# A change to a kernel

A Trainium2 kernel in Tile for eight cores. Each change is traced through the code before it is run; then its result is given, and at the end why.

## The inputs

From the reference program:

~~~python
kernel_name = 'mk_xattn_ffn_d1_seqx_r4_675066'
~~~

The reference program's inputs, by name, type and shape, before any split over the cores:

~~~text
x: bfloat16 [8, 256, 512]
ctx_2048: bfloat16 [8, 256, 512]
L0_xattn_Wq: bfloat16 [512, 512]
L0_xattn_bq: bfloat16 [512]
L0_xattn_Wkv: bfloat16 [512, 1024]
L0_xattn_bkv: bfloat16 [1024]
L0_xattn_Wp: bfloat16 [512, 512]
L0_xattn_bp: bfloat16 [512]
L0_ffn_w_gating: bfloat16 [2, 512, 2048]
L0_ffn_w_linear: bfloat16 [2048, 512]
~~~

## The kernel

This version passes the check below.

~~~python
import math
import concourse.bass as bass
import concourse.masks as masks
from concourse import mybir
DT = mybir.dt
AF = mybir.ActivationFunctionType
ALU = mybir.AluOpType
AX = mybir.AxisListType
BF, F32, F16, I16, U16, U8 = DT.bfloat16, DT.float32, DT.float16, DT.int16, DT.uint16, DT.uint8
LN255 = math.log(255.0)
RND16 = float(2.0**30)
def input_shard_spec():
    c8 = ("core_a", "core_b", "hbm")
    return {
        "x": (c8, None, None),
        "ctx_2048": (c8, None, None),
        "L0_ffn_w_gating": (None, None, c8),
        "L0_ffn_w_linear": (c8, None),
    }
def kernel(tc, ins, outs):
    nc = tc.nc
    out = outs[0]
    x, ctx = ins["x"], ins["ctx_2048"]
    Wq, bq = ins["L0_xattn_Wq"], ins["L0_xattn_bq"]
    Wkv, bkv = ins["L0_xattn_Wkv"], ins["L0_xattn_bkv"]
    Wp, bp = ins["L0_xattn_Wp"], ins["L0_xattn_bp"]
    Wg, Wl = ins["L0_ffn_w_gating"], ins["L0_ffn_w_linear"]
    scale = 1.0 / math.sqrt(32.0)
    with (
        tc.sbuf_pool(name="const", bufs=1) as cp,
        tc.sbuf_pool(name="work", bufs=2) as wp,
        tc.sbuf_pool(name="pp", bufs=3) as p3,
        tc.psum_pool(name="ps", bufs=1) as pp,
    ):
        def ps_s(shape, dtype=F32):
            return pp.tile(shape, dtype, name="ps_s", tag="s", bufs=3)
        def ps_t(shape, dtype=F32):
            return pp.tile(shape, dtype, name="ps_t", tag="t", bufs=1)
        def ps_o(shape, dtype=F32):
            return pp.tile(shape, dtype, name="ps_o", tag="o", bufs=1)
        ctx_sb = cp.tile([128, 2, 512], BF, name="ctx_sb")
        x_sb = cp.tile([128, 2, 512], BF, name="x_sb")
        wk_sb = cp.tile([128, 4, 512], BF, name="wk_sb")
        wv_sb = cp.tile([128, 4, 512], BF, name="wv_sb")
        wq_sb = cp.tile([128, 4, 512], BF, name="wq_sb")
        wp_sb = cp.tile([128, 4, 512], BF, name="wp_sb")
        bkv_sb = cp.tile([1, 1024], BF, name="bkv_sb")
        bq_sb = cp.tile([1, 512], BF, name="bq_sb")
        bp_sb = cp.tile([1, 512], BF, name="bp_sb")
        wgr = cp.tile([128, 2, 4, 256], BF, name="wgr")
        wlr = cp.tile([128, 2, 512], BF, name="wlr")
        nc.sync.dma_start(out=ctx_sb[:], in_=ctx[0].rearrange("(t p) c -> p t c", p=128))
        nc.scalar.dma_start(out=wk_sb[:], in_=Wkv[:, 0:512].rearrange("(a p) c -> p a c", p=128))
        nc.sync.dma_start(out=bkv_sb[:], in_=bkv[None, :])
        nc.sync.dma_start(out=x_sb[:], in_=x[0].rearrange("(t p) c -> p t c", p=128))
        nc.scalar.dma_start(out=wv_sb[:], in_=Wkv[:, 512:1024].rearrange("(a p) c -> p a c", p=128))
        nc.sync.dma_start(out=bq_sb[:], in_=bq[None, :])
        nc.sync.dma_start(out=wq_sb[:], in_=Wq[:, :].rearrange("(a p) c -> p a c", p=128))
        nc.sync.dma_start(out=wp_sb[:], in_=Wp[:, :].rearrange("(a p) c -> p a c", p=128))
        nc.sync.dma_start(out=bp_sb[:], in_=bp[None, :])
        nc.sync.dma_start(out=wgr[:, 0], in_=Wg[0].rearrange("(a p) f -> p a f", p=128))
        nc.sync.dma_start(out=wgr[:, 1], in_=Wg[1].rearrange("(a p) f -> p a f", p=128))
        nc.sync.dma_start(out=wlr[:], in_=Wl[:, :].rearrange("(b p) c -> p b c", p=128))
        idb = cp.tile([128, 128], BF, name="idb")
        masks.make_identity(nc, idb[:])
        idf = cp.tile([128, 128], F32, name="idf")
        masks.make_identity(nc, idf[:])
        ones = cp.tile([1, 256], BF, name="ones")
        nc.vector.memset(ones[:], 1.0)
        mhalf = cp.tile([128, 1], F32, name="mhalf")
        nc.vector.memset(mhalf[:], -0.5)
        qz = cp.tile([128, 4, 4, 256], BF, name="qz")
        nc.vector.memset(qz[:].rearrange("p a b c -> p (a b c)").bitcast(DT.uint32), 0)
        kt = [cp.tile([128, 8, 256], BF, name=f"kt{g}") for g in range(4)]
        vall = cp.tile([128, 8, 2, 512], BF, name="vall")
        vmx_all = cp.tile([128, 8, 4], F32, name="vmx_all")
        wg_all = cp.tile([128, 8, 2048], BF, name="wg_all")
        wl_all = cp.tile([128, 8, 1024], BF, name="wl_all")
        y_all = [cp.tile([128, 8, 512], BF, name=f"y_all{i}") for i in range(2)]
        with tc.collective(
            replica_groups=[list(range(8))],
            shared_outs=[t[:] for t in (*kt, vall, vmx_all, wg_all, wl_all, *y_all)],
            sems=10,
        ) as cc:
            def bcast(dst, src, k):
                inc = cc.remote_dma_broadcast_einops(dst, src, remote_sem=cc.sems[k], repeat="R p f -> S p R f")
                cc.wait_inc(cc.sems[k], inc, acquire=[dst])
            def transpose_tok(src_sb, name):
                dst = cp.tile([128, 4, 256], BF, name=name)
                pt = ps_s([128, 4, 256], BF)
                for t in range(2):
                    for a in range(4):
                        nc.tensor.transpose(pt[:, a, t * 128:(t + 1) * 128], src_sb[:, t, a * 128:(a + 1) * 128], idb[:])
                nc.scalar.copy(dst[:, 0:2], pt[:, 0:2])
                nc.vector.tensor_copy(dst[:, 2:4], pt[:, 2:4])
                return dst
            def proj_tok(aT, w_sb, b_ap, t):
                pt = ps_s([128, 512])
                for a in range(4):
                    nc.tensor.matmul(pt[:], lhsT=aT[:, a, t * 128:(t + 1) * 128], rhs=w_sb[:, a, :], start=(a == 0), stop=False)
                nc.tensor.matmul(pt[:], lhsT=ones[:, 0:128], rhs=b_ap, start=False, stop=True)
                return pt
            def quant_heads(pt, deq, pre, sign):
                mx = wp.tile([128, 16], F32, name="mx")
                nc.vector.tensor_reduce(out=mx[:], in_=pt[:].rearrange("p (h d) -> p h d", d=32), axis=AX.X, op=ALU.max, apply_absolute_value=True)
                s = wp.tile([128, 16], F32, name="s")
                nc.vector.tensor_scalar(out=s[:], in0=mx[:], scalar1=pre / 127.0, scalar2=1e-8, op0=ALU.mult, op1=ALU.max)
                r = wp.tile([128, 16], F32, name="r")
                nc.vector.reciprocal(r[:], s[:])
                if pre != 1.0:
                    nc.vector.tensor_scalar(out=r[:], in0=r[:], scalar1=pre, scalar2=None, op0=ALU.mult)
                if sign != 1.0:
                    nc.vector.tensor_scalar(out=s[:], in0=s[:], scalar1=sign, scalar2=None, op0=ALU.mult)
                qi = wp.tile([128, 512], I16, name="qi")
                nc.vector.tensor_tensor(
                    out=qi[:].rearrange("p (h d) -> p h d", d=32), in0=pt[:].rearrange("p (h d) -> p h d", d=32),
                    in1=r[:].unsqueeze(2).to_broadcast([128, 16, 32]), op=ALU.mult)
                nc.vector.tensor_tensor(
                    out=deq.rearrange("p (h d) -> p h d", d=32), in0=qi[:].rearrange("p (h d) -> p h d", d=32),
                    in1=s[:].unsqueeze(2).to_broadcast([128, 16, 32]), op=ALU.mult)
            ctxT = transpose_tok(ctx_sb, "ctxT")
            kd = cp.tile([128, 2, 512], BF, name="kd")
            for t in range(2):
                quant_heads(proj_tok(ctxT, wk_sb, bkv_sb[:, 0:512], t), kd[:, t, :], 1.0, 1.0)
            ktl = cp.tile([128, 4, 256], BF, name="ktl")
            pk = ps_s([128, 4, 256], BF)
            for g in range(4):
                for t in range(2):
                    nc.tensor.transpose(pk[:, g, t * 128:(t + 1) * 128], kd[:, t, g * 128:(g + 1) * 128], idb[:])
            nc.scalar.copy(ktl[:, 0:2], pk[:, 0:2])
            nc.vector.tensor_copy(ktl[:, 2:4], pk[:, 2:4])
            pv = ps_s([128, 4, 256])
            for g in range(4):
                for a in range(4):
                    nc.tensor.matmul(pv[:, g, :], lhsT=wv_sb[:, a, g * 128:(g + 1) * 128], rhs=ctxT[:, a, :], start=(a == 0), stop=False)
                nc.tensor.matmul(pv[:, g, :], lhsT=bkv_sb[:, 512 + g * 128:512 + (g + 1) * 128], rhs=ones[:, 0:256], start=False, stop=True)
            vmx = cp.tile([128, 4], F32, name="vmx")
            nc.vector.tensor_reduce(out=vmx[:], in_=pv[:], axis=AX.X, op=ALU.max, apply_absolute_value=True)
            bcast(kt[0][:], ktl[:, 0], 0)
            bcast(vmx_all[:], vmx[:], 4)
            bcast(kt[1][:], ktl[:, 1], 1)
            def ln_stats(src):
                st = wp.tile([128, 6], F32, name="st")
                nc.vector.bn_stats(out=st[:], in_=src)
                mv = wp.tile([128, 2], F32, name="mv")
                nc.vector.bn_aggr(out=mv[:], in_=st[:])
                ve = wp.tile([128, 1], F32, name="ve")
                nc.vector.tensor_scalar(out=ve[:], in0=mv[:, 1:2], scalar1=1e-5, scalar2=None, op0=ALU.add)
                rs = wp.tile([128, 1], F32, name="rs")
                nc.gpsimd.tensor_tensor(out=rs[:], in0=ve[:], in1=mhalf[:], op=ALU.pow)
                return mv, rs
            xn = cp.tile([128, 2, 512], BF, name="xn")
            for t in range(2):
                mv, rs = ln_stats(x_sb[:, t, :])
                nc.vector.tensor_scalar(out=xn[:, t, :], in0=x_sb[:, t, :], scalar1=mv[:, 0:1], scalar2=rs[:], op0=ALU.subtract, op1=ALU.mult)
            xT = transpose_tok(xn, "xT")
            qd = cp.tile([128, 2, 512], BF, name="qd")
            for t in range(2):
                quant_heads(proj_tok(xT, wq_sb, bq_sb[:], t), qd[:, t, :], scale, -1.0)
            pq = ps_s([128, 4, 256], BF)
            for g in range(4):
                for t in range(2):
                    nc.tensor.transpose(pq[:, g, t * 128:(t + 1) * 128], qd[:, t, g * 128:(g + 1) * 128], idb[:])
            for j in range(4):
                eng = nc.scalar.copy if j % 2 else nc.vector.tensor_copy
                eng(qz[32 * j:32 * j + 32, :, j, :], pq[32 * j:32 * j + 32, :, :])
            vm = cp.tile([128, 4], F32, name="vm")
            nc.vector.tensor_reduce(out=vm[:], in_=vmx_all[:].rearrange("p r g -> p g r"), axis=AX.X, op=ALU.max)
            vs = cp.tile([128, 4], F32, name="vs")
            nc.vector.tensor_scalar(out=vs[:], in0=vm[:], scalar1=1.0 / 127.0, scalar2=1e-8, op0=ALU.mult, op1=ALU.max)
            vr = cp.tile([128, 4], F32, name="vr")
            nc.vector.reciprocal(vr[:], vs[:])
            vi = cp.tile([128, 4, 256], I16, name="vi")
            vd = cp.tile([128, 4, 256], BF, name="vd")
            for g in range(4):
                nc.scalar.activation(out=vi[:, g], in_=pv[:, g], func=AF.Copy, scale=vr[:, g:g + 1])
            for g in range(4):
                nc.vector.tensor_scalar(out=vd[:, g], in0=vi[:, g], scalar1=vs[:, g:g + 1], scalar2=None, op0=ALU.mult)
            pvt = ps_t([128, 2, 512], BF)
            for t in range(2):
                for g in range(4):
                    nc.tensor.transpose(pvt[:, t, g * 128:(g + 1) * 128], vd[:, g, t * 128:(t + 1) * 128], idb[:])
            vl = cp.tile([128, 2, 512], BF, name="vl")
            nc.scalar.copy(vl[:], pvt[:])
            bcast(vall[:].rearrange("p r t c -> p r (t c)"), vl[:].rearrange("p t c -> p (t c)"), 5)
            bcast(kt[2][:], ktl[:, 2], 2)
            bcast(kt[3][:], ktl[:, 3], 3)
            def e4m3(dst, src, pre=None):
                dh, du = dst.bitcast(F16), dst.bitcast(U16)
                if pre is None:
                    nc.vector.tensor_scalar(out=dh, in0=src, scalar1=2.0**-8, scalar2=None, op0=ALU.mult)
                else:
                    pre(dh)
                nc.vector.tensor_scalar(out=du, in0=du, scalar1=RND16, scalar2=-RND16, op0=ALU.add, op1=ALU.add)
                nc.vector.tensor_scalar(out=dst, in0=dh, scalar1=2.0**8, scalar2=None, op0=ALU.mult)
            wgf, wlf = wgr[:].rearrange("p u a f -> p (u a f)"), wlr[:].rearrange("p b c -> p (b c)")
            e4m3(wgf, wgf)
            e4m3(wlf, wlf)
            bcast(wg_all[:], wgf, 6)
            bcast(wl_all[:], wlf, 7)
            wga = wg_all[:].rearrange("p r (u a f) -> p r u a f", u=2, a=4)
            wla = wl_all[:].rearrange("p r (b c) -> p r b c", b=2)
            for t in range(2):
                o_ps = ps_o([128, 512])
                den = wp.tile([128, 16, 2], F32, name="den")
                for h in range(16):
                    g, j = divmod(h, 4)
                    sh = []
                    pm = p3.tile([128, 2], F32, name="pm")
                    for half in range(2):
                        s_ps = ps_s([128, 1024])
                        for c in range(2):
                            r0 = half * 4 + c * 2
                            nc.tensor.matmul(s_ps[:, c * 512:(c + 1) * 512], lhsT=qz[:, g, j, t * 128:(t + 1) * 128],
                                             rhs=kt[g][:, r0:r0 + 2, :].rearrange("p r k -> p (r k)"), start=True, stop=True)
                        nc.vector.tensor_reduce(out=pm[:, half:half + 1], in_=s_ps[:], axis=AX.X, op=ALU.min)
                        sh.append(s_ps)
                    bias = p3.tile([128, 1], F32, name="bias")
                    nc.vector.tensor_scalar(out=bias[:], in0=pm[:, 0:1], scalar1=pm[:, 1:2], scalar2=LN255, op0=ALU.min, op1=ALU.add)
                    pu = p3.tile([128, 2, 1024], U8, name="pu")
                    for half in range(2):
                        nc.scalar.activation(
                            out=pu[:, half].rearrange("p (k w b) -> p k b w", k=2, b=4),
                            in_=sh[half][:].rearrange("p (k b w) -> p k b w", k=2, b=4),
                            func=AF.Exp, scale=-1.0, bias=bias[:], accum_out=den[:, h, half:half + 1])
                    pt = ps_t([128, 512])
                    puf = pu[:].rearrange("p a k -> p (a k)").bitcast(F32)
                    for c in range(4):
                        nc.tensor.transpose(pt[:, c * 128:(c + 1) * 128], puf[:, c * 128:(c + 1) * 128], idf[:])
                    pw = p3.tile([128, 1024], U16, name="pw")
                    if h % 3 == 2:
                        nc.vector.tensor_copy(pw[:], pt[:].bitcast(U16))
                    else:
                        nc.scalar.copy(pw[:], pt[:].bitcast(U16))
                    pb = p3.tile([128, 4, 128, 4], BF, name="pb")
                    nc.gpsimd.tensor_copy(pb[:].rearrange("p c q b -> p (c q b)"), pw[:].bitcast(U8))
                    for c in range(4):
                        for b in range(4):
                            k = c * 4 + b
                            nc.tensor.matmul(o_ps[:, h * 32:(h + 1) * 32], lhsT=pb[:, c, :, b],
                                             rhs=vall[:, k // 2, k % 2, h * 32:(h + 1) * 32], start=(k == 0), stop=(k == 15))
                dt_ = wp.tile([128, 16], F32, name="dt_")
                nc.vector.tensor_tensor(out=dt_[:], in0=den[:, :, 0], in1=den[:, :, 1], op=ALU.add)
                rd = wp.tile([128, 16], F32, name="rd")
                nc.vector.reciprocal(rd[:], dt_[:])
                on = wp.tile([128, 512], BF, name="on")
                nc.vector.tensor_tensor(out=on[:].rearrange("p (h d) -> p h d", d=32), in0=o_ps[:].rearrange("p (h d) -> p h d", d=32),
                                        in1=rd[:].unsqueeze(2).to_broadcast([128, 16, 32]), op=ALU.mult)
                def tr4(src):
                    ptt = ps_t([128, 4, 128], BF)
                    for a in range(4):
                        nc.tensor.transpose(ptt[:, a], src[:, a * 128:(a + 1) * 128], idb[:])
                    dst = wp.tile([128, 4, 128], BF, name="tr4")
                    nc.vector.tensor_copy(dst[:], ptt[:])
                    return dst
                oT = tr4(on)
                ap_ = ps_t([128, 512])
                for a in range(4):
                    nc.tensor.matmul(ap_[:], lhsT=oT[:, a], rhs=wp_sb[:, a, :], start=(a == 0), stop=False)
                nc.tensor.matmul(ap_[:], lhsT=ones[:, 0:128], rhs=bp_sb[:], start=False, stop=True)
                x1 = wp.tile([128, 512], F32, name="x1")
                nc.vector.tensor_tensor(out=x1[:], in0=ap_[:], in1=x_sb[:, t, :], op=ALU.add)
                mv, rs = ln_stats(x1[:])
                rs8 = wp.tile([128, 1], F32, name="rs8")
                nc.vector.tensor_scalar(out=rs8[:], in0=rs[:], scalar1=2.0**-8, scalar2=None, op0=ALU.mult)
                xq = wp.tile([128, 512], BF, name="xq")
                e4m3(xq[:], None, pre=lambda dst: nc.vector.tensor_scalar(
                    out=dst, in0=x1[:], scalar1=mv[:, 0:1], scalar2=rs8[:], op0=ALU.subtract, op1=ALU.mult))
                x2T = tr4(xq)
                act = wp.tile([128, 16, 128], BF, name="act")
                for f4 in range(4):
                    gp = ps_s([128, 2, 4, 128])
                    for u in range(2):
                        for i in range(4):
                            f = f4 * 4 + i
                            for a in range(4):
                                nc.tensor.matmul(gp[:, u, i, :], lhsT=wga[:, f // 2, u, a, (f % 2) * 128:(f % 2) * 128 + 128],
                                                 rhs=x2T[:, a], start=(a == 0), stop=(a == 3))
                    gl = wp.tile([128, 512], BF, name="gl")
                    nc.scalar.activation(out=gl[:], in_=gp[:, 0].rearrange("p i q -> p (i q)"), func=AF.Gelu_apprx_tanh)
                    e4m3(act[:, f4 * 4:f4 * 4 + 4].rearrange("p i q -> p (i q)"), None, pre=lambda dst: nc.vector.scalar_tensor_tensor(
                        out=dst, in0=gp[:, 1].rearrange("p i q -> p (i q)"), scalar=2.0**-8, in1=gl[:], op0=ALU.mult, op1=ALU.mult))
                yp = ps_o([128, 512])
                for f in range(16):
                    nc.tensor.matmul(yp[:], lhsT=act[:, f], rhs=wla[:, f // 2, f % 2, :], start=(f == 0), stop=(f == 15))
                y = wp.tile([128, 512], BF, name="y")
                nc.vector.tensor_tensor(out=y[:], in0=yp[:], in1=x1[:], op=ALU.add)
                bcast(y_all[t][:], y[:], 8 + t)
                nc.sync.dma_start(out=out[:, t * 128:(t + 1) * 128, :].rearrange("r p c -> p r c"), in_=y_all[t][:])
~~~

## The check

Each version is built for the chip and then run in the instruction-level simulator with its race detector on. The run must end, and the outputs must be finite and agree with the reference within bounds. A version can fail by a data race, a semaphore race, a deadlock, NaN or inf, wrong values, a read of memory that it has not written, or a refusal by the build. The simulator fills memory that was never written with NaN and refuses most reads of bytes that still belong to an earlier tile. Tile gives a tile its slot at its first write; tiles of one tag take their slots in the order in which the code first writes them, while other ready work may be reordered; a deadlock over slots is found when the kernel is built. The race detector takes semaphore waits and drains, with what follows from them, as order. Queue order serves between TensorE's matmuls and transposes, except in the row-tile case below; on another engine it does not order a compute instruction's write after an earlier compute instruction's read, whatever the distance. It also counts as data races, when nothing orders them, two engines on one PSUM bank and 32-partition quadrant, reads included; two matmuls from different row tiles of one tiling mode into one bank and quadrant; and two Pool instructions in which different Q7 cores both read or both write the same 16 partitions, the cores being counted from each operand's start partition. A wait on an engine's compute instruction covers its earlier compute instructions. Most reads of SBUF or PSUM bytes last written under another tensor's name are refused, padding included.

## Change 1, to the kernel above

~~~diff
--- before.py
+++ after.py
@@ -7,6 +7,7 @@
 ALU = mybir.AluOpType
 AX = mybir.AxisListType
 BF, F32, F16, I16, U16, U8 = DT.bfloat16, DT.float32, DT.float16, DT.int16, DT.uint16, DT.uint8
+ET = mybir.EngineType
 LN255 = math.log(255.0)
 RND16 = float(2.0**30)
 def input_shard_spec():
@@ -30,14 +31,7 @@
         tc.sbuf_pool(name="const", bufs=1) as cp,
         tc.sbuf_pool(name="work", bufs=2) as wp,
         tc.sbuf_pool(name="pp", bufs=3) as p3,
-        tc.psum_pool(name="ps", bufs=1) as pp,
     ):
-        def ps_s(shape, dtype=F32):
-            return pp.tile(shape, dtype, name="ps_s", tag="s", bufs=3)
-        def ps_t(shape, dtype=F32):
-            return pp.tile(shape, dtype, name="ps_t", tag="t", bufs=1)
-        def ps_o(shape, dtype=F32):
-            return pp.tile(shape, dtype, name="ps_o", tag="o", bufs=1)
         ctx_sb = cp.tile([128, 2, 512], BF, name="ctx_sb")
         x_sb = cp.tile([128, 2, 512], BF, name="x_sb")
         wk_sb = cp.tile([128, 4, 512], BF, name="wk_sb")
@@ -52,19 +46,17 @@
         nc.sync.dma_start(out=ctx_sb[:], in_=ctx[0].rearrange("(t p) c -> p t c", p=128))
         nc.scalar.dma_start(out=wk_sb[:], in_=Wkv[:, 0:512].rearrange("(a p) c -> p a c", p=128))
         nc.sync.dma_start(out=bkv_sb[:], in_=bkv[None, :])
-        nc.sync.dma_start(out=x_sb[:], in_=x[0].rearrange("(t p) c -> p t c", p=128))
-        nc.scalar.dma_start(out=wv_sb[:], in_=Wkv[:, 512:1024].rearrange("(a p) c -> p a c", p=128))
+        nc.scalar.dma_start(out=x_sb[:], in_=x[0].rearrange("(t p) c -> p t c", p=128))
+        nc.sync.dma_start(out=wv_sb[:], in_=Wkv[:, 512:1024].rearrange("(a p) c -> p a c", p=128))
+        nc.scalar.dma_start(out=wq_sb[:], in_=Wq[:, :].rearrange("(a p) c -> p a c", p=128))
         nc.sync.dma_start(out=bq_sb[:], in_=bq[None, :])
-        nc.sync.dma_start(out=wq_sb[:], in_=Wq[:, :].rearrange("(a p) c -> p a c", p=128))
-        nc.sync.dma_start(out=wp_sb[:], in_=Wp[:, :].rearrange("(a p) c -> p a c", p=128))
-        nc.sync.dma_start(out=bp_sb[:], in_=bp[None, :])
         nc.sync.dma_start(out=wgr[:, 0], in_=Wg[0].rearrange("(a p) f -> p a f", p=128))
         nc.sync.dma_start(out=wgr[:, 1], in_=Wg[1].rearrange("(a p) f -> p a f", p=128))
         nc.sync.dma_start(out=wlr[:], in_=Wl[:, :].rearrange("(b p) c -> p b c", p=128))
+        nc.sync.dma_start(out=wp_sb[:], in_=Wp[:, :].rearrange("(a p) c -> p a c", p=128))
+        nc.sync.dma_start(out=bp_sb[:], in_=bp[None, :])
         idb = cp.tile([128, 128], BF, name="idb")
         masks.make_identity(nc, idb[:])
-        idf = cp.tile([128, 128], F32, name="idf")
-        masks.make_identity(nc, idf[:])
         ones = cp.tile([1, 256], BF, name="ones")
         nc.vector.memset(ones[:], 1.0)
         mhalf = cp.tile([128, 1], F32, name="mhalf")
@@ -82,63 +74,10 @@
             shared_outs=[t[:] for t in (*kt, vall, vmx_all, wg_all, wl_all, *y_all)],
             sems=10,
         ) as cc:
+            arrivals = []
             def bcast(dst, src, k):
                 inc = cc.remote_dma_broadcast_einops(dst, src, remote_sem=cc.sems[k], repeat="R p f -> S p R f")
-                cc.wait_inc(cc.sems[k], inc, acquire=[dst])
-            def transpose_tok(src_sb, name):
-                dst = cp.tile([128, 4, 256], BF, name=name)
-                pt = ps_s([128, 4, 256], BF)
-                for t in range(2):
-                    for a in range(4):
-                        nc.tensor.transpose(pt[:, a, t * 128:(t + 1) * 128], src_sb[:, t, a * 128:(a + 1) * 128], idb[:])
-                nc.scalar.copy(dst[:, 0:2], pt[:, 0:2])
-                nc.vector.tensor_copy(dst[:, 2:4], pt[:, 2:4])
-                return dst
-            def proj_tok(aT, w_sb, b_ap, t):
-                pt = ps_s([128, 512])
-                for a in range(4):
-                    nc.tensor.matmul(pt[:], lhsT=aT[:, a, t * 128:(t + 1) * 128], rhs=w_sb[:, a, :], start=(a == 0), stop=False)
-                nc.tensor.matmul(pt[:], lhsT=ones[:, 0:128], rhs=b_ap, start=False, stop=True)
-                return pt
-            def quant_heads(pt, deq, pre, sign):
-                mx = wp.tile([128, 16], F32, name="mx")
-                nc.vector.tensor_reduce(out=mx[:], in_=pt[:].rearrange("p (h d) -> p h d", d=32), axis=AX.X, op=ALU.max, apply_absolute_value=True)
-                s = wp.tile([128, 16], F32, name="s")
-                nc.vector.tensor_scalar(out=s[:], in0=mx[:], scalar1=pre / 127.0, scalar2=1e-8, op0=ALU.mult, op1=ALU.max)
-                r = wp.tile([128, 16], F32, name="r")
-                nc.vector.reciprocal(r[:], s[:])
-                if pre != 1.0:
-                    nc.vector.tensor_scalar(out=r[:], in0=r[:], scalar1=pre, scalar2=None, op0=ALU.mult)
-                if sign != 1.0:
-                    nc.vector.tensor_scalar(out=s[:], in0=s[:], scalar1=sign, scalar2=None, op0=ALU.mult)
-                qi = wp.tile([128, 512], I16, name="qi")
-                nc.vector.tensor_tensor(
-                    out=qi[:].rearrange("p (h d) -> p h d", d=32), in0=pt[:].rearrange("p (h d) -> p h d", d=32),
-                    in1=r[:].unsqueeze(2).to_broadcast([128, 16, 32]), op=ALU.mult)
-                nc.vector.tensor_tensor(
-                    out=deq.rearrange("p (h d) -> p h d", d=32), in0=qi[:].rearrange("p (h d) -> p h d", d=32),
-                    in1=s[:].unsqueeze(2).to_broadcast([128, 16, 32]), op=ALU.mult)
-            ctxT = transpose_tok(ctx_sb, "ctxT")
-            kd = cp.tile([128, 2, 512], BF, name="kd")
-            for t in range(2):
-                quant_heads(proj_tok(ctxT, wk_sb, bkv_sb[:, 0:512], t), kd[:, t, :], 1.0, 1.0)
-            ktl = cp.tile([128, 4, 256], BF, name="ktl")
-            pk = ps_s([128, 4, 256], BF)
-            for g in range(4):
-                for t in range(2):
-                    nc.tensor.transpose(pk[:, g, t * 128:(t + 1) * 128], kd[:, t, g * 128:(g + 1) * 128], idb[:])
-            nc.scalar.copy(ktl[:, 0:2], pk[:, 0:2])
-            nc.vector.tensor_copy(ktl[:, 2:4], pk[:, 2:4])
-            pv = ps_s([128, 4, 256])
-            for g in range(4):
-                for a in range(4):
-                    nc.tensor.matmul(pv[:, g, :], lhsT=wv_sb[:, a, g * 128:(g + 1) * 128], rhs=ctxT[:, a, :], start=(a == 0), stop=False)
-                nc.tensor.matmul(pv[:, g, :], lhsT=bkv_sb[:, 512 + g * 128:512 + (g + 1) * 128], rhs=ones[:, 0:256], start=False, stop=True)
-            vmx = cp.tile([128, 4], F32, name="vmx")
-            nc.vector.tensor_reduce(out=vmx[:], in_=pv[:], axis=AX.X, op=ALU.max, apply_absolute_value=True)
-            bcast(kt[0][:], ktl[:, 0], 0)
-            bcast(vmx_all[:], vmx[:], 4)
-            bcast(kt[1][:], ktl[:, 1], 1)
+                arrivals.append(cc.wait_inc(cc.sems[k], inc, acquire=[dst]))
             def ln_stats(src):
                 st = wp.tile([128, 6], F32, name="st")
                 nc.vector.bn_stats(out=st[:], in_=src)
@@ -149,42 +88,6 @@
                 rs = wp.tile([128, 1], F32, name="rs")
                 nc.gpsimd.tensor_tensor(out=rs[:], in0=ve[:], in1=mhalf[:], op=ALU.pow)
                 return mv, rs
-            xn = cp.tile([128, 2, 512], BF, name="xn")
-            for t in range(2):
-                mv, rs = ln_stats(x_sb[:, t, :])
-                nc.vector.tensor_scalar(out=xn[:, t, :], in0=x_sb[:, t, :], scalar1=mv[:, 0:1], scalar2=rs[:], op0=ALU.subtract, op1=ALU.mult)
-            xT = transpose_tok(xn, "xT")
-            qd = cp.tile([128, 2, 512], BF, name="qd")
-            for t in range(2):
-                quant_heads(proj_tok(xT, wq_sb, bq_sb[:], t), qd[:, t, :], scale, -1.0)
-            pq = ps_s([128, 4, 256], BF)
-            for g in range(4):
-                for t in range(2):
-                    nc.tensor.transpose(pq[:, g, t * 128:(t + 1) * 128], qd[:, t, g * 128:(g + 1) * 128], idb[:])
-            for j in range(4):
-                eng = nc.scalar.copy if j % 2 else nc.vector.tensor_copy
-                eng(qz[32 * j:32 * j + 32, :, j, :], pq[32 * j:32 * j + 32, :, :])
-            vm = cp.tile([128, 4], F32, name="vm")
-            nc.vector.tensor_reduce(out=vm[:], in_=vmx_all[:].rearrange("p r g -> p g r"), axis=AX.X, op=ALU.max)
-            vs = cp.tile([128, 4], F32, name="vs")
-            nc.vector.tensor_scalar(out=vs[:], in0=vm[:], scalar1=1.0 / 127.0, scalar2=1e-8, op0=ALU.mult, op1=ALU.max)
-            vr = cp.tile([128, 4], F32, name="vr")
-            nc.vector.reciprocal(vr[:], vs[:])
-            vi = cp.tile([128, 4, 256], I16, name="vi")
-            vd = cp.tile([128, 4, 256], BF, name="vd")
-            for g in range(4):
-                nc.scalar.activation(out=vi[:, g], in_=pv[:, g], func=AF.Copy, scale=vr[:, g:g + 1])
-            for g in range(4):
-                nc.vector.tensor_scalar(out=vd[:, g], in0=vi[:, g], scalar1=vs[:, g:g + 1], scalar2=None, op0=ALU.mult)
-            pvt = ps_t([128, 2, 512], BF)
-            for t in range(2):
-                for g in range(4):
-                    nc.tensor.transpose(pvt[:, t, g * 128:(g + 1) * 128], vd[:, g, t * 128:(t + 1) * 128], idb[:])
-            vl = cp.tile([128, 2, 512], BF, name="vl")
-            nc.scalar.copy(vl[:], pvt[:])
-            bcast(vall[:].rearrange("p r t c -> p r (t c)"), vl[:].rearrange("p t c -> p (t c)"), 5)
-            bcast(kt[2][:], ktl[:, 2], 2)
-            bcast(kt[3][:], ktl[:, 3], 3)
             def e4m3(dst, src, pre=None):
                 dh, du = dst.bitcast(F16), dst.bitcast(U16)
                 if pre is None:
@@ -193,97 +96,200 @@
                     pre(dh)
                 nc.vector.tensor_scalar(out=du, in0=du, scalar1=RND16, scalar2=-RND16, op0=ALU.add, op1=ALU.add)
                 nc.vector.tensor_scalar(out=dst, in0=dh, scalar1=2.0**8, scalar2=None, op0=ALU.mult)
-            wgf, wlf = wgr[:].rearrange("p u a f -> p (u a f)"), wlr[:].rearrange("p b c -> p (b c)")
-            e4m3(wgf, wgf)
-            e4m3(wlf, wlf)
-            bcast(wg_all[:], wgf, 6)
-            bcast(wl_all[:], wlf, 7)
+            with tc.psum_pool(name="pre", bufs=1) as pre:
+                def transpose_tok(src_sb, name):
+                    dst = cp.tile([128, 4, 256], BF, name=name)
+                    pt = pre.tile([128, 4, 256], BF, name="tr", tag="tr", bufs=2)
+                    for t in range(2):
+                        for a in range(4):
+                            nc.tensor.transpose(pt[:, a, t * 128:(t + 1) * 128], src_sb[:, t, a * 128:(a + 1) * 128], idb[:])
+                    nc.scalar.copy(dst[:], pt[:])
+                    return dst
+                def proj_tok(aT, w_sb, b_ap, t):
+                    pt = pre.tile([128, 512], F32, name="proj", tag="proj", bufs=2)
+                    for a in range(4):
+                        nc.tensor.matmul(pt[:], lhsT=aT[:, a, t * 128:(t + 1) * 128], rhs=w_sb[:, a, :], start=(a == 0), stop=False)
+                    nc.tensor.matmul(pt[:], lhsT=ones[:, 0:128], rhs=b_ap, start=False, stop=True)
+                    return pt
+                def quant_heads(pt, deq, pre_, sign):
+                    v3 = "p (h d) -> p h d"
+                    mx = wp.tile([128, 16], F32, name="mx")
+                    nc.vector.tensor_reduce(out=mx[:], in_=pt[:].rearrange(v3, d=32), axis=AX.X, op=ALU.max, apply_absolute_value=True)
+                    s = wp.tile([128, 16], F32, name="s")
+                    nc.vector.tensor_scalar(out=s[:], in0=mx[:], scalar1=1.0 / 127.0, scalar2=1e-8 / pre_, op0=ALU.mult, op1=ALU.max)
+                    r = wp.tile([128, 16], F32, name="r")
+                    nc.vector.reciprocal(r[:], s[:])
+                    if pre_ * sign != 1.0:
+                        nc.vector.tensor_scalar(out=s[:], in0=s[:], scalar1=sign * pre_, scalar2=None, op0=ALU.mult)
+                    qi = wp.tile([128, 512], I16, name="qi")
+                    nc.vector.tensor_tensor(out=qi[:].rearrange(v3, d=32), in0=pt[:].rearrange(v3, d=32),
+                                            in1=r[:].unsqueeze(2).to_broadcast([128, 16, 32]), op=ALU.mult)
+                    nc.vector.tensor_tensor(out=deq.rearrange(v3, d=32), in0=qi[:].rearrange(v3, d=32),
+                                            in1=s[:].unsqueeze(2).to_broadcast([128, 16, 32]), op=ALU.mult)
+                with tc.manual_schedule(engines={ET.PE, ET.DVE, ET.Activation}):
+                    ctxT = transpose_tok(ctx_sb, "ctxT")
+                    kd = cp.tile([128, 2, 512], BF, name="kd")
+                    pks = [proj_tok(ctxT, wk_sb, bkv_sb[:, 0:512], t) for t in range(2)]
+                    xn = cp.tile([128, 2, 512], BF, name="xn")
+                    for t in range(2):
+                        quant_heads(pks[t], kd[:, t, :], 1.0, 1.0)
+                    ktl = cp.tile([128, 4, 256], BF, name="ktl")
+                    pv = pre.tile([128, 4, 256], F32, name="pv")
+                    for g in range(4):
+                        for a in range(4):
+                            nc.tensor.matmul(pv[:, g, :], lhsT=wv_sb[:, a, g * 128:(g + 1) * 128], rhs=ctxT[:, a, :], start=(a == 0), stop=False)
+                        nc.tensor.matmul(pv[:, g, :], lhsT=bkv_sb[:, 512 + g * 128:512 + (g + 1) * 128], rhs=ones[:, 0:256], start=False, stop=True)
+                    pk = pre.tile([128, 4, 256], BF, name="tr", tag="tr", bufs=2)
+                    for t in range(2):
+                        for g in range(4):
+                            nc.tensor.transpose(pk[:, g, t * 128:(t + 1) * 128], kd[:, t, g * 128:(g + 1) * 128], idb[:])
+                    nc.scalar.copy(ktl[:], pk[:])
+                    vmx = cp.tile([128, 4], F32, name="vmx")
+                    nc.vector.tensor_reduce(out=vmx[:], in_=pv[:], axis=AX.X, op=ALU.max, apply_absolute_value=True)
+                    bcast(vmx_all[:], vmx[:], 4)
+                    bcast(kt[0][:], ktl[:, 0], 0)
+                    bcast(kt[1][:], ktl[:, 1], 1)
+                    bcast(kt[2][:], ktl[:, 2], 2)
+                    bcast(kt[3][:], ktl[:, 3], 3)
+                    for t in range(2):
+                        mv, rs = ln_stats(x_sb[:, t, :])
+                        nc.vector.tensor_scalar(out=xn[:, t, :], in0=x_sb[:, t, :], scalar1=mv[:, 0:1], scalar2=rs[:], op0=ALU.subtract, op1=ALU.mult)
+                    xT = transpose_tok(xn, "xT")
+                    qd = cp.tile([128, 2, 512], BF, name="qd")
+                    pqs = [proj_tok(xT, wq_sb, bq_sb[:], t) for t in range(2)]
+                    for t in range(2):
+                        quant_heads(pqs[t], qd[:, t, :], scale, -1.0)
+                    pq = pre.tile([128, 4, 256], BF, name="tr", tag="tr", bufs=2)
+                    for t in range(2):
+                        for g in range(4):
+                            nc.tensor.transpose(pq[:, g, t * 128:(t + 1) * 128], qd[:, t, g * 128:(g + 1) * 128], idb[:])
+                    for j in range(4):
+                        eng = nc.scalar.copy if j % 2 else nc.vector.tensor_copy
+                        eng(qz[32 * j:32 * j + 32, :, j, :], pq[32 * j:32 * j + 32, :, :])
+                    vm = cp.tile([128, 4], F32, name="vm")
+                    nc.vector.tensor_reduce(out=vm[:], in_=vmx_all[:].rearrange("p r g -> p g r"), axis=AX.X, op=ALU.max)
+                    vs = cp.tile([128, 4], F32, name="vs")
+                    nc.vector.tensor_scalar(out=vs[:], in0=vm[:], scalar1=1.0 / 127.0, scalar2=1e-8, op0=ALU.mult, op1=ALU.max)
+                    vr = cp.tile([128, 4], F32, name="vr")
+                    nc.vector.reciprocal(vr[:], vs[:])
+                    vi = cp.tile([128, 4, 256], I16, name="vi")
+                    vd = cp.tile([128, 4, 256], BF, name="vd")
+                    for g in range(4):
+                        nc.scalar.activation(out=vi[:, g], in_=pv[:, g], func=AF.Copy, scale=vr[:, g:g + 1])
+                    for g in range(4):
+                        nc.vector.tensor_scalar(out=vd[:, g], in0=vi[:, g], scalar1=vs[:, g:g + 1], scalar2=None, op0=ALU.mult)
+                    pvt = pre.tile([128, 2, 512], BF, name="tr", tag="tr", bufs=2)
+                    for t in range(2):
+                        for g in range(4):
+                            nc.tensor.transpose(pvt[:, t, g * 128:(g + 1) * 128], vd[:, g, t * 128:(t + 1) * 128], idb[:])
+                    vl = cp.tile([128, 2, 512], BF, name="vl")
+                    nc.scalar.copy(vl[:], pvt[:])
+                    bcast(vall[:].rearrange("p r t c -> p r (t c)"), vl[:].rearrange("p t c -> p (t c)"), 5)
+                    wgf, wlf = wgr[:].rearrange("p u a f -> p (u a f)"), wlr[:].rearrange("p b c -> p (b c)")
+                    e4m3(wgf, wgf)
+                    e4m3(wlf, wlf)
+                    bcast(wg_all[:], wgf, 6)
+                    bcast(wl_all[:], wlf, 7)
             wga = wg_all[:].rearrange("p r (u a f) -> p r u a f", u=2, a=4)
             wla = wl_all[:].rearrange("p r (b c) -> p r b c", b=2)
-            for t in range(2):
-                o_ps = ps_o([128, 512])
-                den = wp.tile([128, 16, 2], F32, name="den")
-                for h in range(16):
-                    g, j = divmod(h, 4)
-                    sh = []
-                    pm = p3.tile([128, 2], F32, name="pm")
-                    for half in range(2):
-                        s_ps = ps_s([128, 1024])
-                        for c in range(2):
-                            r0 = half * 4 + c * 2
-                            nc.tensor.matmul(s_ps[:, c * 512:(c + 1) * 512], lhsT=qz[:, g, j, t * 128:(t + 1) * 128],
-                                             rhs=kt[g][:, r0:r0 + 2, :].rearrange("p r k -> p (r k)"), start=True, stop=True)
-                        nc.vector.tensor_reduce(out=pm[:, half:half + 1], in_=s_ps[:], axis=AX.X, op=ALU.min)
-                        sh.append(s_ps)
-                    bias = p3.tile([128, 1], F32, name="bias")
-                    nc.vector.tensor_scalar(out=bias[:], in0=pm[:, 0:1], scalar1=pm[:, 1:2], scalar2=LN255, op0=ALU.min, op1=ALU.add)
-                    pu = p3.tile([128, 2, 1024], U8, name="pu")
-                    for half in range(2):
-                        nc.scalar.activation(
-                            out=pu[:, half].rearrange("p (k w b) -> p k b w", k=2, b=4),
-                            in_=sh[half][:].rearrange("p (k b w) -> p k b w", k=2, b=4),
-                            func=AF.Exp, scale=-1.0, bias=bias[:], accum_out=den[:, h, half:half + 1])
-                    pt = ps_t([128, 512])
-                    puf = pu[:].rearrange("p a k -> p (a k)").bitcast(F32)
-                    for c in range(4):
-                        nc.tensor.transpose(pt[:, c * 128:(c + 1) * 128], puf[:, c * 128:(c + 1) * 128], idf[:])
-                    pw = p3.tile([128, 1024], U16, name="pw")
-                    if h % 3 == 2:
-                        nc.vector.tensor_copy(pw[:], pt[:].bitcast(U16))
-                    else:
-                        nc.scalar.copy(pw[:], pt[:].bitcast(U16))
-                    pb = p3.tile([128, 4, 128, 4], BF, name="pb")
-                    nc.gpsimd.tensor_copy(pb[:].rearrange("p c q b -> p (c q b)"), pw[:].bitcast(U8))
-                    for c in range(4):
-                        for b in range(4):
-                            k = c * 4 + b
-                            nc.tensor.matmul(o_ps[:, h * 32:(h + 1) * 32], lhsT=pb[:, c, :, b],
+            with tc.psum_pool(name="att", bufs=1, reuse_waits="tile") as pp:
+                ring = pp.tile([128, 7, 512], F32, name="ring")
+                o_ps = pp.tile([128, 512], F32, name="o_ps")
+                nb = [0]
+                def banks(n, lim):
+                    r = [(nb[0] + i) % lim for i in range(n)]
+                    nb[0] = (nb[0] + n) % lim
+                    return r
+                for t in range(2):
+                    lim = 7
+                    den = wp.tile([128, 16, 4], F32, name="den")
+                    nc.gpsimd.memset(den[:], 0.0)
+                    for h in range(16):
+                        g, j = divmod(h, 4)
+                        bk = banks(4, lim)
+                        pm = p3.tile([128, 4], F32, name="pm")
+                        for c in range(4):
+                            nc.tensor.matmul(ring[:, bk[c], :], lhsT=qz[:, g, j, t * 128:(t + 1) * 128],
+                                             rhs=kt[g][:, 2 * c:2 * c + 2, :].rearrange("p r k -> p (r k)"), start=True, stop=True)
+                            nc.vector.tensor_reduce(out=pm[:, c:c + 1], in_=ring[:, bk[c], :], axis=AX.X, op=ALU.min)
+                        mn = p3.tile([128, 1], F32, name="mn")
+                        nc.vector.tensor_reduce(out=mn[:], in_=pm[:], axis=AX.X, op=ALU.min)
+                        bias = p3.tile([128, 1], F32, name="bias")
+                        nc.vector.tensor_scalar(out=bias[:], in0=mn[:], scalar1=LN255, scalar2=None, op0=ALU.add)
+                        pu = p3.tile([128, 8, 128, 2], U8, name="pu", bufs=6)
+                        pieces = [(0, 1), (1, 1), (2, 2)] if bk[3] == bk[2] + 1 else [(0, 1), (1, 2), (3, 1)]
+                        for c, n in pieces:
+                            nc.scalar.activation(
+                                out=pu[:, 2 * c:2 * (c + n)].rearrange("p r w b -> p r b w"),
+                                in_=ring[:, bk[c]:bk[c] + n, :].rearrange("p n (r b w) -> p (n r) b w", r=2, b=2),
+                                func=AF.Exp, scale=-1.0, bias=bias[:], accum_out=den[:, h, c:c + 1])
+                        pT = p3.tile([128, 8, 128], U16, name="pT")
+                        tr = nc.sync.dma_start(out=pT[:], in_=pu[:].rearrange("p r w b -> p (r w b)").bitcast(U16), transpose=True)
+                        if t == 0 and h == 0:
+                            for w in arrivals:
+                                tc.add_manual_dep(tr.ins, w.ins.name, mybir.DependencyInfo(mybir.DependencyClass.Sync, mybir.DependencyReason.DATA), reason="remote writes end before crossbar transposes")
+                        pb = p3.tile([128, 8, 128, 2], BF, name="pb")
+                        nc.gpsimd.tensor_copy(pb[:].rearrange("p r q b -> p (r q b)"), pT[:].rearrange("p r q -> p (r q)").bitcast(U8))
+                        for k in range(16):
+                            nc.tensor.matmul(o_ps[:, h * 32:(h + 1) * 32], lhsT=pb[:, k // 2, :, k % 2],
                                              rhs=vall[:, k // 2, k % 2, h * 32:(h + 1) * 32], start=(k == 0), stop=(k == 15))
-                dt_ = wp.tile([128, 16], F32, name="dt_")
-                nc.vector.tensor_tensor(out=dt_[:], in0=den[:, :, 0], in1=den[:, :, 1], op=ALU.add)
-                rd = wp.tile([128, 16], F32, name="rd")
-                nc.vector.reciprocal(rd[:], dt_[:])
-                on = wp.tile([128, 512], BF, name="on")
-                nc.vector.tensor_tensor(out=on[:].rearrange("p (h d) -> p h d", d=32), in0=o_ps[:].rearrange("p (h d) -> p h d", d=32),
-                                        in1=rd[:].unsqueeze(2).to_broadcast([128, 16, 32]), op=ALU.mult)
-                def tr4(src):
-                    ptt = ps_t([128, 4, 128], BF)
+                    dt_ = wp.tile([128, 16], F32, name="dt_")
+                    nc.vector.tensor_reduce(out=dt_[:], in_=den[:], axis=AX.X, op=ALU.add)
+                    rd = wp.tile([128, 16], F32, name="rd")
+                    nc.vector.reciprocal(rd[:], dt_[:])
+                    on = wp.tile([128, 512], BF, name="on")
+                    nc.vector.tensor_tensor(out=on[:].rearrange("p (h d) -> p h d", d=32), in0=o_ps[:].rearrange("p (h d) -> p h d", d=32),
+                                            in1=rd[:].unsqueeze(2).to_broadcast([128, 16, 32]), op=ALU.mult)
+                    def tr4(src):
+                        (b,) = banks(1, lim)
+                        ptt = ring[:, b, :].bitcast(BF)[:, 0:512].rearrange("p (a q) -> p a q", a=4)
+                        for a in range(4):
+                            nc.tensor.transpose(ptt[:, a], src[:, a * 128:(a + 1) * 128], idb[:])
+                        dst = wp.tile([128, 4, 128], BF, name="tr4")
+                        nc.vector.tensor_copy(dst[:], ptt)
+                        return dst
+                    oT = tr4(on)
+                    (b,) = banks(1, lim)
+                    ap_ = ring[:, b, :]
                     for a in range(4):
-                        nc.tensor.transpose(ptt[:, a], src[:, a * 128:(a + 1) * 128], idb[:])
-                    dst = wp.tile([128, 4, 128], BF, name="tr4")
-                    nc.vector.tensor_copy(dst[:], ptt[:])
-                    return dst
-                oT = tr4(on)
-                ap_ = ps_t([128, 512])
-                for a in range(4):
-                    nc.tensor.matmul(ap_[:], lhsT=oT[:, a], rhs=wp_sb[:, a, :], start=(a == 0), stop=False)
-                nc.tensor.matmul(ap_[:], lhsT=ones[:, 0:128], rhs=bp_sb[:], start=False, stop=True)
-                x1 = wp.tile([128, 512], F32, name="x1")
-                nc.vector.tensor_tensor(out=x1[:], in0=ap_[:], in1=x_sb[:, t, :], op=ALU.add)
-                mv, rs = ln_stats(x1[:])
-                rs8 = wp.tile([128, 1], F32, name="rs8")
-                nc.vector.tensor_scalar(out=rs8[:], in0=rs[:], scalar1=2.0**-8, scalar2=None, op0=ALU.mult)
-                xq = wp.tile([128, 512], BF, name="xq")
-                e4m3(xq[:], None, pre=lambda dst: nc.vector.tensor_scalar(
-                    out=dst, in0=x1[:], scalar1=mv[:, 0:1], scalar2=rs8[:], op0=ALU.subtract, op1=ALU.mult))
-                x2T = tr4(xq)
-                act = wp.tile([128, 16, 128], BF, name="act")
-                for f4 in range(4):
-                    gp = ps_s([128, 2, 4, 128])
-                    for u in range(2):
+                        nc.tensor.matmul(ap_, lhsT=oT[:, a], rhs=wp_sb[:, a, :], start=(a == 0), stop=False)
+                    nc.tensor.matmul(ap_, lhsT=ones[:, 0:128], rhs=bp_sb[:], start=False, stop=True)
+                    x1 = wp.tile([128, 512], F32, name="x1")
+                    nc.vector.tensor_tensor(out=x1[:], in0=ap_, in1=x_sb[:, t, :], op=ALU.add)
+                    mv, rs = ln_stats(x1[:])
+                    rs8 = wp.tile([128, 1], F32, name="rs8")
+                    nc.vector.tensor_scalar(out=rs8[:], in0=rs[:], scalar1=2.0**-8, scalar2=None, op0=ALU.mult)
+                    xq = wp.tile([128, 512], BF, name="xq")
+                    e4m3(xq[:], None, pre=lambda dst: nc.vector.tensor_scalar(
+                        out=dst, in0=x1[:], scalar1=mv[:, 0:1], scalar2=rs8[:], op0=ALU.subtract, op1=ALU.mult))
+                    x2T = tr4(xq)
+                    gsb = wp.tile([128, 2048], BF, name="gsb", bufs=1)
+                    act = wp.tile([128, 16, 128], BF, name="act", bufs=1)
+                    def hidden(u, f4):
+                        (b,) = banks(1, lim)
+                        gp = ring[:, b, :]
                         for i in range(4):
                             f = f4 * 4 + i
                             for a in range(4):
-                                nc.tensor.matmul(gp[:, u, i, :], lhsT=wga[:, f // 2, u, a, (f % 2) * 128:(f % 2) * 128 + 128],
+                                nc.tensor.matmul(gp[:, i * 128:(i + 1) * 128], lhsT=wga[:, f // 2, u, a, (f % 2) * 128:(f % 2) * 128 + 128],
                                                  rhs=x2T[:, a], start=(a == 0), stop=(a == 3))
-                    gl = wp.tile([128, 512], BF, name="gl")
-                    nc.scalar.activation(out=gl[:], in_=gp[:, 0].rearrange("p i q -> p (i q)"), func=AF.Gelu_apprx_tanh)
-                    e4m3(act[:, f4 * 4:f4 * 4 + 4].rearrange("p i q -> p (i q)"), None, pre=lambda dst: nc.vector.scalar_tensor_tensor(
-                        out=dst, in0=gp[:, 1].rearrange("p i q -> p (i q)"), scalar=2.0**-8, in1=gl[:], op0=ALU.mult, op1=ALU.mult))
-                yp = ps_o([128, 512])
-                for f in range(16):
-                    nc.tensor.matmul(yp[:], lhsT=act[:, f], rhs=wla[:, f // 2, f % 2, :], start=(f == 0), stop=(f == 15))
-                y = wp.tile([128, 512], BF, name="y")
-                nc.vector.tensor_tensor(out=y[:], in0=yp[:], in1=x1[:], op=ALU.add)
-                bcast(y_all[t][:], y[:], 8 + t)
-                nc.sync.dma_start(out=out[:, t * 128:(t + 1) * 128, :].rearrange("r p c -> p r c"), in_=y_all[t][:])
+                        return gp
+                    if t == 0:
+                        for f4 in range(4):
+                            nc.scalar.copy(gsb[:, f4 * 512:(f4 + 1) * 512], hidden(0, f4))
+                        nc.scalar.activation(out=gsb[:], in_=gsb[:], func=AF.Gelu_apprx_tanh)
+                    for f4 in range(4):
+                        gl = gsb[:, f4 * 512:(f4 + 1) * 512]
+                        if t == 1:
+                            nc.scalar.activation(out=gl, in_=hidden(0, f4), func=AF.Gelu_apprx_tanh)
+                        up = hidden(1, f4)
+                        e4m3(act[:, f4 * 4:f4 * 4 + 4].rearrange("p i q -> p (i q)"), None, pre=lambda dst: nc.vector.scalar_tensor_tensor(
+                            out=dst, in0=up, scalar=2.0**-8, in1=gl, op0=ALU.mult, op1=ALU.mult))
+                    (b,) = banks(1, lim)
+                    yp = ring[:, b, :]
+                    for f in range(16):
+                        nc.tensor.matmul(yp, lhsT=act[:, f], rhs=wla[:, f // 2, f % 2, :], start=(f == 0), stop=(f == 15))
+                    y = wp.tile([128, 512], BF, name="y")
+                    nc.vector.tensor_tensor(out=y[:], in0=yp, in1=x1[:], op=ALU.add)
+                    bcast(y_all[t][:], y[:], 8 + t)
+                    nc.sync.dma_start(out=out[:, t * 128:(t + 1) * 128, :].rearrange("r p c -> p r c"), in_=y_all[t][:])
~~~

### Trace

1. The diff in order.
- `ET` is added.
- The shared PSUM pool with tags s, t, o goes.
- Input DMAs are reordered over the sync and scalar queues, and `idf` goes.
- `bcast` now collects the waits in `arrivals`.
- The prologue moves into PSUM pool `pre` (tags tr x2 and proj x2, plus pv) under `manual_schedule` for PE, DVE and Activation, and `quant_heads` is rewritten.
- The main loop uses pool `att`, with `ring` [128,7,512] and `o_ps`. `den` gets 4 columns, and `pu`, `pT`, `pb` take new shapes.
- A DMA transpose replaces the fp32 PE transposes, with a manual dependency on `arrivals`.
- The FFN uses ring banks, and `gsb` and `act` have one buffer.

2. PSUM space. In `pre`, a tr tile is 4*256*2 = 2048 B, so two are 2 banks; proj is 2 banks; pv is 4096 B, 2 banks. That makes 6. In `att`, ring is 7*2048 B and `o_ps` 2048 B, so 8 of 8. The pools are open one after the other, and it fits.

3. SBUF space, in bytes per partition with 32 B padding.
- const: inputs 30720, idb 256, ones 512, mhalf 32, qz 8192, kt 16384, vall 16384, vmx_all 128, wg_all 32768, wl_all 16384, y_all 16384, nine 2048 B tiles (ctxT, kd, xn, ktl, xT, qd, vi, vd, vl) 18432, four small tiles 128. Sum 156704.
- work: one set of double-buffered tiles is 7904, twice 15808; gsb and act add 8192. Sum 24000.
- pp: pm, mn, bias 288; pu 6*2048 = 12288; pT 6144; pb 12288. Sum 31008.
The total is 211712 against about 208 KiB. It fits with about 1,200 B left; the Trainium skill's SBUF page gives the limit only as about 208 KiB, so a small doubt stays.

4. Does the fixed order in the prologue cycle?
- PE: ctxT transposes, proj K0 and K1, pv, pk (waits for kd), xT, proj Q0 and Q1, pq, pvt.
- DVE: quant K0 and K1, vmx, ln, xn, quant Q, qz j=0,2, vm (waits for the remote vmx), vd, e4m3.
- ACT: ctxT copy, ktl, xT, qz j=1,3, vi, vl.
The tr slots go ctxT 0, pk 1, xT 0 (after the ctxT copy), pq 1 (after the ktl copy), pvt 0 (after the xT copy). Both proj slots are free again after quant K. The send of vmx comes before DVE's wait for its arrival, and it needs nothing that follows vm. Every wait points backwards, and every core runs the same order.

5. Is `quant_heads` the same function? Before: s = max(mx*pre/127, 1e-8), r = pre/s. Now s = max(mx/127, 1e-8/pre), r = 1/s, then s *= sign*pre. Both r and s agree algebraically. `e4m3` has its own parameter `pre`, so the pool of that name does no harm.

6. Ring indices. `banks(4,7)` gives h=0: 0,1,2,3; h=1: 4,5,6,0; h=2: 1,2,3,4; h=3: 5,6,0,1; h=5: 6,0,1,2. After 16 heads, 64 mod 7 = 1. Does a two-bank exp ever cross the wrap? At h=1, bk[3]=0 is not 7, so the pieces are bank 4, banks 5-6, bank 0. At h=3, bk[3]=1=0+1, so they are bank 5, bank 6, banks 0-1. At h=5 they are 6, 0, 1-2. A run wraps at one place only, and the else branch is taken only when that place lies between bk[2] and bk[3]; each pair is contiguous.

7. Bank conflicts in one big tile. Matmul h=1 c=3 writes bank 0, which exp h=0 piece 0 reads. Is that ordered? The accesses overlap under one tile, so dependency tracking puts a wait there, and same-bank pairs of two engines within a tensor are serialized. Exp of h follows every min-reduce of h through `bias`, so ACT and DVE do not meet on a bank. `o_ps` is read by DVE after all heads, and the writes of t=1 wait for that read.

8. From `pre` to `att`. Ring's first write is a matmul to bank 0, while pv or tr may still be read by ACT. Every ring and `o_ps` write is by PE, in program order, and the first write of a tile waits for its slot. `reuse_waits="tile"` names a tile-level wait; nothing printed shows a narrower one.

9. Layout. A chunk c holds ranks 2c and 2c+1, with key = b*128+w. `in_` is [128,2n,2,128], and `out` is the matching `p r b w` view of pu[r,w,b]. As U16, pair w holds b=0 in the low byte. The transpose gives pT[w,r,q], 128 by 8*128, a 2-byte dtype on the sync queue into SBUF, which the skill's DMA page requires. pb[w,r,q,b] from bytes is 2048 elements on both sides. Matmul k uses rank k//2 and half k%2, and `vall` has token t*128+p at [p,r,t]. These match for k=0, 7 and 15.

10. `den`. Pieces write columns 0,1,2 or 0,1,3; the remaining one is zero from `nc.gpsimd.memset(den[:], 0.0)`, so nothing unwritten enters the sum. All Pool operands start at partition 0, so the Q7 cores own the same partitions throughout.

11. The manual dependency passes `tr.ins` first and the wait's name second. If it made the arrival wait for the transpose, kt to pu to transpose would be a cycle. The edge names the earlier instruction second, as an edge from a later one to what it depends on; read so, the first transpose follows the eight listed arrivals.

12. Transposes of t=1 against `bcast(y_all[0])`, which is not in that list. The DMA page warns of a hard hang when remote writes and transposes overlap. This core's sends are serialized against transposes by the scheduler; arrivals from other cores are not closed by a printed line. That is a chip hazard, and the listed check names no rule for it. Does serializing cycle? The y of t=0 needs nothing from t=1, so no.

13. FFN. At t=0 each gate bank is copied to bf16 `gsb` before the in-place Gelu, one extra rounding of about 2^-9 relative, small against the e4m3 rounding that follows. `up` and `gl` are used at once inside `e4m3`. `act` with one buffer makes t=1 wait for yp of t=0. `tr4` writes 512 bf16 of a bank contiguously and reads the same ones.

14. Weighing. No fault is certain. The riskiest new access is the reuse of ring banks by PE against ACT's exp reads, closed by tracking on the single `ring` tile. What remains doubtful is the t=1 transposes beside remote arrivals, the roughly 1,200 B of space, and the direction of the manual edge. The forecast is that the version passes.

Verdict before the run: it passes the check (chance of passing: 71 in 100).

### Result

The version failed with a data race.

~~~text
   bass_rust.RaceCondition: Serialization hazard on a cycle of SEngines: remote DMAs cross links from each SEngine to the next, all can be in flight at once, and on at least one SEngine one of them (A) ends, writing SBUF while a crossbar transpose of its destination core can be in flight, and the next (B) starts while a transpose of its sender can. Only the links on the cycle are listed, as kind (chip's routing id, SEngine)>(chip's routing id, SEngine).
   core 6 > core 2: I-1161 (complete once core 2's semaphore $109 >= 10) over D2d (0, 0)>(0, 3); A: transpose I-679 (complete once core 2's semaphore $118 >= 48)
   core 3 > core 4: I-236 (complete once core 4's semaphore $102 >= 10) over D2d (0, 3)>(0, 0); B: transpose I-679 (complete once core 3's semaphore $118 >= 48)
~~~

## Trying a fix

Step 12 saw half of this. I-1161, core 6 into core 2, ends on $109; I-236, core 3 into core 4, on $102. Likely they are the `y_all[0]` and `kt[1]` broadcasts, and I-679 a transpose of t=0. A fast core sends y while core 2 still transposes: A. Core 3's transposes wait for core 3's own `arrivals`, never for core 4 to have received I-236: B. The new line with `transpose=True` set this off. A last y sent to a slower core has the same gap. A repair must order every remote write against the transposes at both of its ends. Token broadcasts into SBUF would themselves arrive beside transposes, so the crossbar line goes: TensorE transposes probabilities through a ring bank, as fp32 words, the form that passed.

~~~diff
--- before.py
+++ after.py
@@ -58,4 +58,6 @@
         idb = cp.tile([128, 128], BF, name="idb")
         masks.make_identity(nc, idb[:])
+        idf = cp.tile([128, 128], F32, name="idf")
+        masks.make_identity(nc, idf[:])
         ones = cp.tile([1, 256], BF, name="ones")
         nc.vector.memset(ones[:], 1.0)
@@ -75,8 +77,7 @@
             sems=10,
         ) as cc:
-            arrivals = []
             def bcast(dst, src, k):
                 inc = cc.remote_dma_broadcast_einops(dst, src, remote_sem=cc.sems[k], repeat="R p f -> S p R f")
-                arrivals.append(cc.wait_inc(cc.sems[k], inc, acquire=[dst]))
+                cc.wait_inc(cc.sems[k], inc, acquire=[dst])
             def ln_stats(src):
                 st = wp.tile([128, 6], F32, name="st")
@@ -217,20 +218,21 @@
                         bias = p3.tile([128, 1], F32, name="bias")
                         nc.vector.tensor_scalar(out=bias[:], in0=mn[:], scalar1=LN255, scalar2=None, op0=ALU.add)
-                        pu = p3.tile([128, 8, 128, 2], U8, name="pu", bufs=6)
+                        pu = p3.tile([128, 4, 128, 4], U8, name="pu", bufs=5)
                         pieces = [(0, 1), (1, 1), (2, 2)] if bk[3] == bk[2] + 1 else [(0, 1), (1, 2), (3, 1)]
                         for c, n in pieces:
                             nc.scalar.activation(
-                                out=pu[:, 2 * c:2 * (c + n)].rearrange("p r w b -> p r b w"),
-                                in_=ring[:, bk[c]:bk[c] + n, :].rearrange("p n (r b w) -> p (n r) b w", r=2, b=2),
+                                out=pu[:, c:c + n].rearrange("p k w b -> p k b w"),
+                                in_=ring[:, bk[c]:bk[c] + n, :].rearrange("p k (b w) -> p k b w", b=4),
                                 func=AF.Exp, scale=-1.0, bias=bias[:], accum_out=den[:, h, c:c + 1])
-                        pT = p3.tile([128, 8, 128], U16, name="pT")
-                        tr = nc.sync.dma_start(out=pT[:], in_=pu[:].rearrange("p r w b -> p (r w b)").bitcast(U16), transpose=True)
-                        if t == 0 and h == 0:
-                            for w in arrivals:
-                                tc.add_manual_dep(tr.ins, w.ins.name, mybir.DependencyInfo(mybir.DependencyClass.Sync, mybir.DependencyReason.DATA), reason="remote writes end before crossbar transposes")
-                        pb = p3.tile([128, 8, 128, 2], BF, name="pb")
-                        nc.gpsimd.tensor_copy(pb[:].rearrange("p r q b -> p (r q b)"), pT[:].rearrange("p r q -> p (r q)").bitcast(U8))
+                        (b,) = banks(1, lim)
+                        puf = pu[:].rearrange("p k w b -> p (k w b)").bitcast(F32)
+                        for c in range(4):
+                            nc.tensor.transpose(ring[:, b, c * 128:(c + 1) * 128], puf[:, c * 128:(c + 1) * 128], idf[:])
+                        pT = p3.tile([128, 1024], U16, name="pT")
+                        nc.vector.tensor_copy(pT[:], ring[:, b, :].bitcast(U16))
+                        pb = p3.tile([128, 4, 128, 4], BF, name="pb")
+                        nc.gpsimd.tensor_copy(pb[:].rearrange("p c q b -> p (c q b)"), pT[:].bitcast(U8))
                         for k in range(16):
-                            nc.tensor.matmul(o_ps[:, h * 32:(h + 1) * 32], lhsT=pb[:, k // 2, :, k % 2],
+                            nc.tensor.matmul(o_ps[:, h * 32:(h + 1) * 32], lhsT=pb[:, k // 4, :, k % 4],
                                              rhs=vall[:, k // 2, k % 2, h * 32:(h + 1) * 32], start=(k == 0), stop=(k == 15))
                     dt_ = wp.tile([128, 16], F32, name="dt_")
~~~

No crossbar transpose is left, so neither kind of cycle can form. Each head now takes five ring banks; a run of four still wraps at most once, so both piece lists stay contiguous. Key c*512+b*128+w still meets rank k//2 and half k%2. `idf` adds 512 B and a fifth instead of sixth `pu` buffer frees 2048 B. The new risk is a second fault that the message hid. Chance of passing: 84 in 100.

The patched version passed the check.

The run confirms that no reported hazard is left with the crossbar transposes gone; the patched version was not run on a chip. It cures the fault, but gives up the change's DMA transpose: TensorE and VectorE again do that work, with a fifth ring bank per head. "A repair must order every remote write against the transposes at both of its ends" is too strong: the message needs both A and B, so ruling out every A would do. The cut of `pu` to five buffers was not tested alone.

## Why change 1 failed

The rule is in the message and in the Trainium skill's debugging page: remote writes that can all be in flight at once must not close a cycle of SEngines in which at least one receives a write into SBUF while the receiving core transposes and sends a write while the sender transposes.

The page describes a hard DMA hang on trn2, so a chip is at risk too. The first kernel transposed on TensorE, so it had no crossbar transpose.

The trace in hindsight. Step 12 went wrong. It reached the place, then set it aside: "That is a chip hazard, and the listed check names no rule for it." The absence of a printed rule was taken as a reason to forecast a pass, and step 14 kept the place only as a doubt and called the reuse of ring banks the riskiest new access, although the skill page gives the condition and the kernel's own `reason="remote writes end before crossbar transposes"` states the aim.

It also looked only at transposes of t=1. A core that is behind may still be in its t=0 transposes when a faster core sends `y`, since that sender needs only the prologue's data from it. For sends it relied on the scheduler, while the message gives a send as B.

Step 11 asked only about the direction of the edge. All eight entries that `arrivals` holds when it is used count incoming writes, so they do not by themselves show that this core's own sends have landed elsewhere. The two `bcast(y_all[t][:], ...)` come after the list is used.

The space sums recount correctly: 156704 + 24000 + 31008 = 211712. The patched version keeps the ring, and the run reports no fault in it.

To carry over. When a crossbar DMA transpose is added to a multi-core kernel, list every remote write, later ones and semaphore updates included. Where writes that can be in flight together close a cycle of cores or of SEngines beside transposes, as the skill page describes, it has to be broken, for example by an order across cores that separates each write from the receiver's transposes, or by transposing on TensorE as in the patch. A wait on this core's arrivals does not by itself show that its own sends have landed, and it does not hold back a faster peer's next send.
